# A change to a kernel

A Trainium2 kernel in Tile for eight cores. Each change is traced through the code before it is run; then its result is given, and at the end why.

## The inputs

From the reference program:

~~~python
kernel_name = 'mk_metaformer_d1_conv_nchw512_d042e2'
~~~

The reference program's inputs, by name, type and shape, before any split over the cores:

~~~text
x: bfloat16 [8, 512, 32, 32]
L0_conv_Wq: bfloat16 [512, 512]
L0_conv_bq: bfloat16 [512]
L0_conv_Wk: bfloat16 [512, 512]
L0_conv_bk: bfloat16 [512]
L0_conv_Wv: bfloat16 [512, 512]
L0_conv_bv: bfloat16 [512]
L0_conv_Wo: bfloat16 [512, 512]
L0_conv_bo: bfloat16 [512]
L0_ffn_gate_weight: bfloat16 [512, 16]
L0_ffn_w1: bfloat16 [16, 512, 512]
L0_ffn_b1: bfloat16 [16, 512]
L0_ffn_w2: bfloat16 [16, 512, 512]
L0_ffn_b2: bfloat16 [16, 512]
~~~

## The kernel

This version passes the check below.

~~~python
import contextlib
import numpy as np
import concourse.bass as bass
import concourse.tile as tile
from concourse import mybir
from concourse.libnrt import PhysicalAddress, get_dma_mask_from_physical, logical_to_physical_core_id
F32 = mybir.dt.float32
BF = mybir.dt.bfloat16
I32 = mybir.dt.int32
U32 = mybir.dt.uint32
I16 = mybir.dt.int16
ACT = mybir.ActivationFunctionType
ALU = mybir.AluOpType
AX = mybir.AxisListType.X
ET = mybir.EngineType
C, N, H, D, E, K = 512, 1024, 8, 64, 16, 128
def input_shard_spec():
    return {"x": (("core_a", "core_b", "hbm"), None, None, None)}
def _consts():
    i = np.arange(128)
    f = np.zeros((128, 130), np.float32)
    f[:, 0:128] = np.eye(128)
    f[:, 128] = i // 16 + 1
    f[:, 129] = i
    a = np.zeros((128, 512), np.float32)
    a[:, 0:128] = np.eye(128)
    a[:, 128:256] = i[:, None] < i[None, :]
    a[:, 256:384] = (i[:, None] % 16) == (i[None, :] % 16)
    a[:, 384:512] = i[None, :]
    return f, (a.view(np.uint32) >> 16).astype(np.int16)
def kernel(tc: tile.TileContext, ins: dict, outs: list) -> None:
    nc = tc.nc
    pe, act, dve, pool, sp = nc.tensor, nc.scalar, nc.vector, nc.gpsimd, nc.sync
    x_d = ins["x"].rearrange("b (k p) h w -> p (b k) (h w)", p=128)
    Wd = {n: ins["L0_conv_W" + n].rearrange("(k p) c -> p k c", p=128) for n in "qkvo"}
    col = lambda ap: ap.rearrange("(k p) -> p k", p=128)
    out_d = outs[0].rearrange("r (k p) h w -> p k r (h w)", p=128)
    w1_d = ins["L0_ffn_w1"].rearrange("e (k p) f -> p e k f", p=128)
    w2_d = ins["L0_ffn_w2"].rearrange("e (k p) f -> p e k f", p=128)
    cf, cb16 = _consts()
    constf_d = nc.inline_tensor(cf, name="kconstf")
    constb_d = nc.inline_tensor(cb16, name="kconstb")
    acc = [nc.dram_tensor(f"acc{j}", [N, 256], BF, kind="Internal") for j in range(2)]
    z_dram = nc.dram_tensor("z_rows", [N, C + 2 * E], I16, kind="Internal")
    with (
        tc.tile_pool(name="keep", bufs=1) as keep,
        tc.tile_pool(name="wts", bufs=15) as wts,
        tc.tile_pool(name="small", bufs=2) as small,
        tc.tile_pool(name="zz", bufs=3) as zz,
    ):
        act.preload_act_table_set("natural_log_exp_and_others")
        xs = keep.tile([128, 4, N], BF, name="xs", tag="ht0")
        Wraw = {}
        WoR = keep.tile([128, 4, C], BF, name="WoR")
        half = lambda h: slice(h * 512, h * 512 + 512)
        for k in range(4):
            (sp if k % 2 == 0 else act).dma_start(out=xs[:, k, half(0)], in_=x_d[:, k, half(0)])
        cb16t = keep.tile([128, 512], I16, name="cb16")
        pool.dma_start(out=cb16t[:], in_=constb_d[:, :])
        cst = keep.tile([128, 130], F32, name="cst")
        pool.dma_start(out=cst[:], in_=constf_d[:, :])
        identf = cst[:, 0:128]
        ones = keep.tile([128, 128], BF, name="ones")
        dve.memset(ones[:], 1.0)
        wsrc = keep.tile([128, 512], BF, name="wsrc")
        dve.memset(wsrc[:], 0.0)
        onesn = keep.tile([128, 128], BF, name="onesn")
        dve.memset(onesn[:], 1.0 / C)
        eps6 = keep.tile([128, 1], F32, name="eps6")
        dve.memset(eps6[:], 1e-6)
        eps5 = keep.tile([128, 1], F32, name="eps5")
        dve.memset(eps5[:], 1e-5)
        row0 = keep.tile([128, 128], BF, name="row0")
        brow = keep.tile([128, C], BF, name="brow")
        b1p = keep.tile([128, C], BF, name="b1p")
        b2p = keep.tile([128, C], BF, name="b2p")
        dve.memset(row0[:], 0.0)
        dve.memset(row0[0:1, :], 1.0)
        for tz in (brow, b1p, b2p):
            dve.memset(tz[:], 0.0)
        bcols = keep.tile([128, 4, 4], BF, name="bcols")
        for i, n in enumerate("qkvo"):
            pool.dma_start(out=bcols[:, i, :], in_=col(ins["L0_conv_b" + n]))
        bkf = keep.tile([128, 1], F32, name="bkf")
        pool.tensor_copy(out=bkf[:], in_=bcols[:, 1, 0:1])
        bocol, bvcol = bcols[:, 3, :], bcols[:, 2, :]
        pool.dma_start(out=brow[0:1, :], in_=ins["L0_conv_bo"].rearrange("(o f) -> o f", o=1))
        gw = keep.tile([128, 4, E], BF, name="gw")
        pool.dma_start(out=gw[:], in_=ins["L0_ffn_gate_weight"].rearrange("(k p) e -> p k e", p=128))
        pool.dma_start(out=b1p[0:E, :], in_=ins["L0_ffn_b1"][:, :])
        pool.dma_start(out=b2p[0:E, :], in_=ins["L0_ffn_b2"][:, :])
        tokio = keep.tile([128, N], I16, name="tokio")
        pool.iota(tokio[:], pattern=[[1, N]], base=0, channel_multiplier=0)
        cb = cb16t[:].bitcast(BF)
        ident, triu, bmat, iota128 = cb[:, 0:128], cb[:, 128:256], cb[:, 256:384], cb[:, 384:512]
        jcol, pcol = cst[:, 128:129], cst[:, 129:130]
        rc = keep.tile([128, 8, 2], BF, name="rc")
        OT = keep.tile([128, 4, N], BF, name="OT", tag="ht1")
        WoT = keep.tile([128, 4, C], BF, name="WoT")
        Wg = keep.tile([128, 4, 2, E], BF, name="Wg")
        rden = keep.tile([128, H, 8], F32, name="rden")
        b1c = keep.tile([128, 4, E], F32, name="b1c")
        bcol = keep.tile([128, 4], F32, name="bcol")
        bc2 = keep.tile([128, 4, 2], BF, name="bc2")
        gsum = keep.tile([128, 2, E], F32, name="gsum")
        mv = keep.tile([128, 8, 2], F32, name="mv")
        rs = keep.tile([128, 8], F32, name="rs")
        nmr = keep.tile([128, 8], F32, name="nmr")
        lgs = keep.tile([128, 8, E], F32, name="lgs")
        zt = keep.tile([128, 256], BF, name="zt")
        dve.memset(zt[:], 0.0)
        def warm_pe(n, ps, lhs=None, cols=512, tag="mm"):
            wp = ps.tile([128, cols], F32, name="wp", tag=tag)
            for _ in range(n):
                l = ones[:] if lhs is None else lhs
                pe.matmul(wp[0:l.shape[1], :], l, wsrc[:, 0:cols], start=True, stop=True)
        def token_tile(t, ps_t, ps_l):
            tp = ps_t.tile([128, C], F32, name="tp", tag="mm")
            ts = slice(t * 128, t * 128 + 128)
            pe.matmul(tp[:], row0[:], brow[:], start=True, stop=False, skip_group_check=True)
            for k in range(4):
                pe.matmul(tp[:], OT[:, k, ts], WoT[:, k, :], start=False, stop=False, skip_group_check=True)
            for k in range(4):
                pe.matmul(tp[:, k * 128:k * 128 + 128], xs[:, k, ts], ident, start=False, stop=k == 3, skip_group_check=True)
            lg = ps_l.tile([128, E], F32, name="lg", tag="mm")
            for k in range(4):
                pe.matmul(lg[:], xs[:, k, ts], gw[:, k, :], start=k == 0, stop=False)
                pe.matmul(lg[:], OT[:, k, ts], Wg[:, k, 0, :], start=False, stop=False)
                pe.matmul(lg[:], OT[:, k, ts], Wg[:, k, 1, :], start=False, stop=k == 3)
            st = small.tile([128, 6], F32, name="st")
            dve.bn_stats(out=st[:], in_=tp[:])
            dve.bn_aggr(out=mv[:, t, :], in_=st[:])
            dve.tensor_copy(out=lgs[:, t, :], in_=lg[:])
            lnv = small.tile([128, 1], F32, name="lnv")
            act.activation(lnv[:], mv[:, t, 1:2], ACT.Ln, bias=eps5[:])
            act.activation(rs[:, t:t + 1], lnv[:], ACT.Exp, scale=-0.5)
            z = zz.tile([128, C], BF, name="z")
            dve.tensor_scalar(out=z[:], in0=tp[:], scalar1=mv[:, t, 0:1], scalar2=rs[:, t:t + 1], op0=ALU.subtract, op1=ALU.mult)
            sp.dma_start(out=z_dram[t * 128:t * 128 + 128, 0:C], in_=z[:].bitcast(I16))
        with (
            tc.tile_pool(name="att", bufs=1) as att,
            tc.tile_pool(name="pp", bufs=5) as pp,
            tc.psum_pool(name="ps_sc", bufs=2) as ps_sc,
            tc.psum_pool(name="ps_av", bufs=1) as ps_av,
            tc.psum_pool(name="ps_mm", bufs=2) as ps_mm,
        ):
            WT = {"o": WoT}
            Wraw["o"] = WoR
            for n in "kqvo":
                if n != "o":
                    Wraw[n] = att.tile([128, 4, C], BF, name="Wr" + n)
                    WT[n] = att.tile([128, 4, C], BF, name="WT" + n)
                sp.dma_start(out=Wraw[n][:], in_=Wd[n])
                if n == "k":
                    sp.dma_start(out=xs[:, :, half(1)], in_=x_d[:, :, half(1)])
            w1s = []
            for e in range(E):
                w = wts.tile([128, 4, C], BF, name=f"w1_{e}", tag="w")
                sp.dma_start(out=w[:], in_=w1_d[:, e])
                w1s.append(w)
            for j in range(2):
                sp.dma_start(out=acc[j][:, :].rearrange("(t p) c -> p t c", p=128), in_=zt[:].unsqueeze(1).to_broadcast([128, 8, 256]))
            xn = att.tile([128, 4, N], BF, name="xn")
            sq = att.tile([128, 4, N], BF, name="sq", tag="big")
            qT = att.tile([128, 4, N], BF, name="qT")
            kp = [att.tile([128, 4, N], BF, name=f"kp{j}") for j in range(2)]
            va = att.tile([128, 8, H, 65], BF, name="va")
            pool.memset(kp[0][64:128, :, :], 0.0)
            pool.memset(kp[1][0:64, :, :], 0.0)
            pool.memset(va[:], 1.0)
            me, m2, rstd, mr = {}, {}, {}, {}
            def stats(h):
                s = half(h)
                me[h] = ps_sc.tile([128, 2, 512], F32, name="me", tag="sc")
                for k in range(4):
                    if k % 2:
                        act.activation(sq[:, k, s], xs[:, k, s], ACT.Square)
                    else:
                        dve.tensor_mul(out=sq[:, k, s], in0=xs[:, k, s], in1=xs[:, k, s])
                for k in range(4):
                    pe.matmul(me[h][:, 0, :], onesn[:], xs[:, k, s], start=k == 0, stop=k == 3)
                for k in (0, 2, 1, 3):
                    pe.matmul(me[h][:, 1, :], onesn[:], sq[:, k, s], start=k == 0, stop=k == 3)
            def var(h):
                m2[h] = att.tile([128, 512], F32, name="m2", bufs=2)
                act.activation(m2[h][:], me[h][:, 0, :], ACT.Square)
                dve.tensor_sub(out=m2[h][:], in0=me[h][:, 1, :], in1=m2[h][:])
            def lnvar(h):
                act.activation(m2[h][:], m2[h][:], ACT.Ln, bias=eps6[:])
            def rstd_(h):
                rstd[h] = att.tile([128, 512], BF, name="rstd", bufs=2)
                act.activation(rstd[h][:], m2[h][:], ACT.Exp, scale=-0.5)
            def normalise(h):
                s = half(h)
                mr[h] = att.tile([128, 512], BF, name="mr", bufs=2)
                dve.tensor_mul(out=mr[h][:], in0=me[h][:, 0, :], in1=rstd[h][:])
                for k in range(4):
                    dve.tensor_tensor(out=xn[:, k, s], in0=xs[:, k, s], in1=rstd[h][:], op=ALU.mult)
                    dve.tensor_tensor(out=xn[:, k, s], in0=xn[:, k, s], in1=mr[h][:], op=ALU.subtract)
            def transpose_c(n, c, eng):
                ps = ps_mm.tile([128, C], BF, name="wtp", tag="mm")
                for o in range(4):
                    pe.transpose(ps[:, o * 128:o * 128 + 128], Wraw[n][:, o, c * 128:c * 128 + 128], ident)
                if eng is act:
                    act.copy(out=WT[n][:, c, :], in_=ps[:])
                else:
                    dve.tensor_copy(out=WT[n][:, c, :], in_=ps[:])
            def transpose_w(n, eng):
                for c in range(4):
                    transpose_c(n, c, eng)
            Otok = att.tile([128, 8, C], BF, name="Otok", tag="big")
            def proj_q(m, h):
                s = slice(h * 512, h * 512 + 512)
                ps = ps_mm.tile([128, 512], F32, name="qp", tag="mm")
                for k in range(4):
                    pe.matmul(ps[:], WT["q"][:, k, m * 128:m * 128 + 128], xn[:, k, s], start=k == 0, stop=k == 3)
                dve.tensor_scalar(out=qT[:, m, s], in0=ps[:], scalar1=bcols[:, 0, m:m + 1], scalar2=None, op0=ALU.add)
            def proj_k(m, h, eng=None):
                s = slice(h * 512, h * 512 + 512)
                ps = ps_mm.tile([128, 512], F32, name="kps", tag="mm")
                for k in range(4):
                    pe.matmul(ps[:], WT["k"][:, k, m * 128:m * 128 + 128], xn[:, k, s], start=k == 0, stop=k == 3)
                for j in range(2):
                    r = slice(j * 64, j * 64 + 64)
                    if j and eng is act:
                        act.activation(kp[j][r, m, s], ps[r, :], ACT.Identity, bias=bkf[r, :])
                        continue
                    dve.tensor_scalar(out=kp[j][r, m, s], in0=ps[r, :], scalar1=bcols[r, 1, m:m + 1], scalar2=None, op0=ALU.add)
            def proj_v(t):
                ps = ps_mm.tile([128, 512], F32, name="vps", tag="mm")
                for k in range(4):
                    pe.matmul(ps[:], xn[:, k, t * 128:t * 128 + 128], WT["v"][:, k, :], start=k == 0, stop=k == 3)
                dve.tensor_copy(out=va[:, t, :, 0:64], in_=ps[:].rearrange("p (h d) -> p h d", h=H))
            def scores(g, m, t):
                sc = ps_sc.tile([128, 2, 512], F32, name="sc", tag="sc")
                for j in range(2):
                    pe.matmul(sc[:, j, :], kp[j][:, m, t * 128:t * 128 + 128], qT[:, m, g * 512:g * 512 + 512], start=True, stop=True)
                p = pp.tile([128, 2, 512], BF, name="p", tag="p")
                act.activation(p[:], sc[:], ACT.Exp, scale=D ** -0.5)
                return p
            av = {}
            def attend(g, m, t, p):
                if t == 0:
                    for j in range(2):
                        av[j] = ps_av.tile([128, 4, 65], F32, name=f"av{j}", tag=f"av{j}")
                for j in range(2):
                    for q in range(4):
                        pe.matmul(av[j][:, q, :], p[:, j, q * 128:q * 128 + 128], va[:, t, 2 * m + j, :],
                                  start=t == 0 and q == 0, stop=t == 7, skip_group_check=True)
                if t == 7:
                    for j in range(2):
                        h = 2 * m + j
                        rd = rden[:, h, g * 4:g * 4 + 4]
                        dve.reciprocal(out=rd, in_=av[j][:, :, 64])
                        dve.tensor_tensor(out=Otok[:, g * 4:g * 4 + 4, h * 64:h * 64 + 64], in0=av[j][:, :, 0:64],
                                          in1=rd.unsqueeze(2).to_broadcast([128, 4, 64]), op=ALU.mult)
            def transpose_o(g, m):
                ps = ps_mm.tile([128, 512], BF, name="otp", tag="mm")
                for q in range(4):
                    pe.transpose(ps[:, q * 128:q * 128 + 128], Otok[:, g * 4 + q, m * 128:m * 128 + 128], ident)
                dve.tensor_copy(out=OT[:, m, g * 512:g * 512 + 512], in_=ps[:])
            def gate_consts():
                ps = ps_mm.tile([128, 4, E], F32, name="wgp", tag="mm")
                for c in range(4):
                    for o in range(4):
                        pe.matmul(ps[:, c, :], WoR[:, o, c * 128:c * 128 + 128], gw[:, o, :], start=o == 0, stop=o == 3)
                dve.tensor_copy(out=Wg[:, :, 0, :], in_=ps[:])
                dve.tensor_sub(out=Wg[:, :, 1, :], in0=ps[:], in1=Wg[:, :, 0, :])
                ps = ps_mm.tile([128, 4, 128], BF, name="b1t", tag="mm")
                for f in range(4):
                    pe.transpose(ps[:, f, :], b1p[:, f * 128:f * 128 + 128], ident)
                dve.tensor_copy(out=b1c[:], in_=ps[:, :, 0:E])
            def bias_consts():
                ps = ps_mm.tile([128, 4], F32, name="bcp", tag="mm")
                for mm_ in range(4):
                    for c in range(4):
                        pe.matmul(ps[:, mm_:mm_ + 1], WoT[:, c, mm_ * 128:mm_ * 128 + 128], bvcol[:, c:c + 1], start=c == 0, stop=c == 3)
                dve.tensor_add(out=bcol[:], in0=ps[:], in1=bocol)
                ps = ps_mm.tile([1, C], F32, name="brp", tag="mm")
                for c in range(4):
                    pe.matmul(ps[:], bvcol[:, c:c + 1], WoT[:, c, :], start=c == 0, stop=c == 3)
                dve.tensor_add(out=brow[0:1, :], in0=ps[:], in1=brow[0:1, :])
                dve.tensor_copy(out=bc2[:, :, 0], in_=bcol[:])
                dve.tensor_sub(out=bc2[:, :, 1], in0=bcol[:], in1=bc2[:, :, 0])
            def gate_sums():
                gs = ps_mm.tile([128, 2, E], F32, name="gsp", tag="mm")
                for c in range(4):
                    pe.matmul(gs[:, 0, :], ones[:], gw[:, c, :], start=c == 0, stop=c == 3)
                for c in range(4):
                    for w in range(2):
                        pe.matmul(gs[:, 1, :], bc2[:, c, w:w + 1].to_broadcast([128, 128]), gw[:, c, :],
                                  start=c == 0 and w == 0, stop=c == 3 and w == 1)
                dve.tensor_copy(out=gsum[:], in_=gs[:])
            def route_consts():
                dve.tensor_copy(out=rc[:, :, 0], in_=pcol.to_broadcast([128, 8]))
                for t in range(8):
                    pool.memset(rc[:, t, 1:2], 128.0 * t)
            extra = {}
            at = lambda g, m, t, f, *a: extra.setdefault((g, m, t), []).append((f, a))
            for t in range(8):
                at(0, 0, t, proj_v, t)
            for m in range(3):
                at(0, m, 3, proj_k, m + 1, 0)
                at(0, m, 5, proj_q, m + 1, 0)
                at(0, m, 6, proj_k, m + 1, 1)
            at(0, 1, 1, transpose_w, "o", dve)
            at(0, 2, 1, gate_consts)
            at(0, 2, 2, bias_consts)
            at(0, 3, 1, gate_sums)
            at(0, 3, 2, route_consts)
            at(0, 3, 5, proj_q, 0, 1)
            at(1, 0, 0, transpose_o, 0, 3)
            for m in range(3):
                at(0, m + 1, 1, transpose_o, 0, m)
                at(1, m, 4, proj_q, m + 1, 1)
                at(1, m + 1, 1, transpose_o, 1, m)
            for t in range(4):
                at(1, t, 2, token_tile, t, ps_mm, ps_mm)
            with tc.manual_schedule(engines={ET.PE, ET.Activation, ET.DVE}):
                warm = lambda n: warm_pe(n, ps_av, cols=256, tag="av0")
                warm(14)
                stats(0)
                var(0)
                warm(4)
                for c in range(4):
                    transpose_c("k", c, dve)
                    warm(2)
                lnvar(0)
                rstd_(0)
                stats(1)
                normalise(0)
                for c in range(4):
                    transpose_c("q", c, act)
                    warm(2)
                var(1)
                lnvar(1)
                proj_k(0, 0, act)
                proj_q(0, 0)
                rstd_(1)
                units = [(g, m, t) for g in range(2) for m in range(4) for t in range(8)]
                ahead = [scores(*u) for u in units[:2]]
                transpose_w("v", dve)
                normalise(1)
            proj_k(0, 1)
            for i, u in enumerate(units):
                if u[:2] == (0, 0):
                    proj_v(u[2])
                attend(*u, ahead.pop(0))
                if i + 2 < len(units):
                    ahead.append(scores(*units[i + 2]))
                for f, a in extra.get(u, ()):
                    if f is not proj_v:
                        f(*a)
            transpose_o(1, 3)
        with tc.tile_pool(name="mid", bufs=1) as mid:
            tT = mid.tile([128, 4, N], BF, name="tT")
            YB = mid.tile([128, E, 256], BF, name="YB")
            G = mid.tile([128, N], BF, name="G")
            posm = mid.tile([128, E, 8], BF, name="posm")
            lo = mid.tile([128, 1], F32, name="lo")
            w2x = contextlib.ExitStack()
            w2p = w2x.enter_context(tc.tile_pool(name="w2p", bufs=1))
            w2as = []
            for e in range(E):
                w = w2p.tile([128, 4, 256], BF, name=f"w2a_{e}")
                sp.dma_start(out=w[:], in_=w2_d[:, e, :, 0:256])
                w2as.append(w)
            with (
                tc.tile_pool(name="srch", bufs=1) as srch,
                tc.psum_pool(name="ps_t", bufs=4) as ps_t,
                tc.psum_pool(name="ps_m", bufs=3) as ps_m,
            ):
                aff = srch.tile([128, 8, E], F32, name="aff")
                affT = mid.tile([128, N], F32, name="affT")
                for t in range(4, 8):
                    token_tile(t, ps_t, ps_m)
                rps = {}
                def resid_mm(i):
                    k, s = i // 2, half(i % 2)
                    rps[i] = ps_t.tile([128, 512], F32, name="ttp", tag="mm")
                    for c in range(4):
                        pe.matmul(rps[i][:], WoT[:, c, k * 128:k * 128 + 128], OT[:, c, s], start=c == 0, stop=False)
                    pe.matmul(rps[i][:], ident, xs[:, k, s], start=False, stop=True)
                def resid_evac(i):
                    k, s = i // 2, half(i % 2)
                    act.activation(tT[:, k, s], rps[i][:], ACT.Identity, bias=bcol[:, k:k + 1])
                onesf = srch.tile([128, 128], F32, name="onesf")
                pool.memset(onesf[:], 1.0)
                order = tc.manual_schedule(engines={ET.PE, ET.Activation, ET.DVE})
                order.__enter__()
                resid_mm(0)
                resid_mm(1)
                thr = srch.tile([128, 1], F32, name="thr0")
                dve.memset(lo[:], 0.0)
                dve.tensor_scalar_mul(out=thr[:], in0=jcol, scalar1=1.0 / 8)
                g3 = lambda ap: ap.unsqueeze(1).to_broadcast([128, 8, E])
                t3 = lambda ap: ap.unsqueeze(2).to_broadcast([128, 8, E])
                la = srch.tile([128, 8, E], F32, name="la")
                lb = srch.tile([128, 8, E], F32, name="lb")
                dve.tensor_tensor(out=la[:], in0=g3(gsum[:, 0, :]), in1=t3(mv[:, :, 0]), op=ALU.mult)
                dve.tensor_tensor(out=la[:], in0=g3(gsum[:, 1, :]), in1=la[:], op=ALU.subtract)
                dve.tensor_tensor(out=la[:], in0=lgs[:], in1=la[:], op=ALU.add)
                dve.tensor_tensor(out=lb[:], in0=la[:], in1=t3(rs[:]), op=ALU.mult)
                mx = srch.tile([128, 8], F32, name="mx")
                dve.tensor_reduce(out=mx[:], in_=lb[:], axis=AX, op=ALU.max)
                dve.tensor_tensor(out=la[:], in0=lb[:], in1=t3(mx[:]), op=ALU.subtract)
                act.activation(lb[:], la[:], ACT.Exp)
                resid_evac(0)
                dve.tensor_reduce(out=mx[:], in_=lb[:], axis=AX, op=ALU.add)
                dve.reciprocal(out=mx[:], in_=mx[:])
                dve.tensor_tensor(out=aff[:], in0=lb[:], in1=t3(mx[:]), op=ALU.mult)
                sp.dma_start(out=z_dram[:, C:C + 2 * E].rearrange("(t p) c -> p t c", p=128), in_=aff[:].bitcast(I16))
                affr = srch.tile([128, 8, 8, E], F32, name="affr")
                for q in range(4):
                    dve.tensor_copy(out=affr[:, 2 * q:2 * q + 2], in_=aff[:, 2 * q:2 * q + 2].unsqueeze(2).to_broadcast([128, 2, 8, E]))
                for hh in range(2):
                    ps = ps_m.tile([128, 512], F32, name="afp", tag="mm")
                    for q in range(4):
                        pe.transpose(ps[:, q * 128:q * 128 + 128], affr[:, hh * 4 + q].rearrange("p j e -> p (j e)"), identf)
                    if hh:
                        act.copy(out=affT[:, hh * 512:hh * 512 + 512], in_=ps[:])
                    else:
                        dve.tensor_copy(out=affT[:, hh * 512:hh * 512 + 512], in_=ps[:])
                junk = srch.tile([128, 512], BF, name="junk")
                junk2 = srch.tile([128, 512], BF, name="junk2")
                ROUNDS = 7
                for it in range(ROUNDS):
                    step, nstep = 8.0 ** -(it + 1), 8.0 ** -(it + 2)
                    cnt = small.tile([128, 1], F32, name="cnt")
                    sgn = small.tile([128, 1], F32, name="sgn")
                    dve.tensor_scalar(out=junk[:], in0=affT[:, 0:512], scalar1=thr[:], scalar2=256.0 - K, op0=ALU.is_ge, op1=ALU.add, accum_out=cnt[:])
                    act.activation(junk2[:], affT[:, 512:1024], ACT.Sign, bias=thr[:], scale=-1.0, accum_out=sgn[:])
                    ind = small.tile([128, 1], BF, name="ind")
                    dve.scalar_tensor_tensor(out=ind[:], in0=cnt[:], scalar=2.0, in1=sgn[:], op0=ALU.mult, op1=ALU.is_ge)
                    ps = ps_m.tile([128, 1], F32, name="np", tag="mm")
                    pe.matmul(ps[:], bmat, ind[:], start=True, stop=True)
                    if it < 6:
                        resid_mm(it + 2)
                    resid_evac(it + 1)
                    if it + 1 < ROUNDS:
                        base = small.tile([128, 1], F32, name="base")
                        dve.scalar_tensor_tensor(out=base[:], in0=jcol, scalar=nstep, in1=lo[:], op0=ALU.mult, op1=ALU.add)
                        thr = srch.tile([128, 1], F32, name=f"thr{it + 1}")
                        dve.scalar_tensor_tensor(out=thr[:], in0=ps[:], scalar=step, in1=base[:], op0=ALU.mult, op1=ALU.add)
                    lo2 = srch.tile([128, 1], F32, name=f"lo{it}")
                    dve.scalar_tensor_tensor(out=lo2[:], in0=ps[:], scalar=step, in1=lo[:], op0=ALU.mult, op1=ALU.add)
                    lo = lo2
                dl = srch.tile([128, E], F32, name="dl")
                dve.tensor_scalar(out=dl[:], in0=identf[:, 0:E], scalar1=lo[:], scalar2=None, op0=ALU.mult)
                tb = ps_m.tile([128, E], F32, name="tb", tag="mm")
                pe.matmul(tb[:], onesf[:], dl[:], start=True, stop=True)
                warm_pe(2, ps_m)
                mask = srch.tile([128, 8, E], BF, name="mask")
                dve.tensor_tensor(out=mask[:], in0=aff[:], in1=g3(tb[:]), op=ALU.is_ge)
                pps = ps_m.tile([128, 8, E], F32, name="pps", tag="mm")
                pe.matmul(pps[:], triu, mask[:], start=True, stop=False, skip_group_check=True)
                for t in range(7):
                    pe.matmul(pps[:, t + 1:8, :], ones[:], mask[:, t:t + 1, :].to_broadcast([128, 7 - t, E]), start=False, stop=t == 6, skip_group_check=True)
                warm_pe(4, ps_m)
                nmask = srch.tile([128, 8, E], F32, name="nmask")
                dve.tensor_scalar(out=nmask[:], in0=mask[:], scalar1=-512.0, scalar2=512.0, op0=ALU.mult, op1=ALU.add)
                dve.tensor_tensor(out=posm[:].rearrange("p e t -> p t e"), in0=pps[:], in1=nmask[:], op=ALU.add)
                order.__exit__(None, None, None)
            idxf = mid.tile([128, E], F32, name="idxf")
            idxi = mid.tile([128, E], I32, name="idxi")
            gate = mid.tile([128, E], F32, name="gate")
            hts = [keep.tile([128, 8, 4, 128], BF, name=f"ht{i}", tag=f"ht{i}") for i in range(2)]
            ht = lambda e, f: hts[e // 8][:, e % 8, f, :]
            w2bs = []
            with (
                tc.tile_pool(name="ff", bufs=3) as ff,
                tc.psum_pool(name="ps_i", bufs=2) as ps_i,
                tc.psum_pool(name="ps_x", bufs=2) as ps_x,
                tc.psum_pool(name="ps_h", bufs=2) as ps_h,
                tc.psum_pool(name="ps_y", bufs=2) as ps_y,
            ):
                xgs = {}
                def route(e):
                    oh = ff.tile([128, 8, 128], BF, name="oh")
                    dve.tensor_tensor(out=oh[:], in0=iota128.unsqueeze(1).to_broadcast([128, 8, 128]),
                                      in1=posm[:, e, :].unsqueeze(2).to_broadcast([128, 8, 128]), op=ALU.is_equal)
                    ip = ps_i.tile([128, 2], F32, name="ip")
                    for t in range(8):
                        pe.matmul(ip[:], oh[:, t, :], rc[:, t, :], start=t == 0, stop=t == 7)
                    dve.tensor_reduce(out=idxf[:, e:e + 1], in_=ip[:], axis=AX, op=ALU.add)
                    dve.tensor_copy(out=idxi[:, e:e + 1], in_=idxf[:, e:e + 1])
                    xg = ff.tile([128, C + 2 * E], I16, name="xg", bufs=5)
                    pool.indirect_dma_start(out=xg[:], out_offset=None, in_=z_dram[:, :],
                                            in_offset=bass.IndirectOffsetOnAxis(ap=idxi[:, e:e + 1].bitcast(U32), axis=0))
                    xgs[e] = xg
                for e in range(0, E, 2):
                    w = wts.tile([128, 2, 4, 256], BF, name=f"w2b_{e}", tag="w")
                    for i in range(2):
                        sp.dma_start(out=w[:, i], in_=w2_d[:, e + i, :, 256:512])
                        w2bs.append(w[:, i])
                def ffn(e):
                    xg = xgs.pop(e)
                    xp = ps_x.tile([128, 4, 128], BF, name="xp")
                    for c in range(4):
                        pe.transpose(xp[:, c, :], xg[:, c * 128:c * 128 + 128].bitcast(BF), ident)
                    xgT = ff.tile([128, 4, 128], BF, name="xgT")
                    dve.tensor_copy(out=xgT[:], in_=xp[:])
                    dve.tensor_copy(out=gate[:, e:e + 1], in_=xg[:, C + 2 * e:C + 2 * e + 2].bitcast(F32))
                    hp = ps_h.tile([128, 4, 128], F32, name="hp", tag="hp")
                    for f in range(4):
                        for c in range(4):
                            pe.matmul(hp[:, f, :], w1s[e][:, c, f * 128:f * 128 + 128], xgT[:, c, :], start=c == 0, stop=c == 3)
                        act.activation(ht(e, f), hp[:, f, :], ACT.Gelu_apprx_tanh, bias=b1c[:, f, e:e + 1])
                def second_a(e):
                    yp = ps_y.tile([128, 256], F32, name="yp")
                    for f in range(4):
                        pe.matmul(yp[:], ht(e, f), w2as[e][:, f, :], start=f == 0, stop=f == 3)
                    YA = ff.tile([128, 256], BF, name="YA", bufs=4)
                    act.mul(out=YA[:], in_=yp[:], mul=gate[:, e:e + 1])
                    pool.indirect_dma_start(out=acc[e % 2][:, :], out_offset=bass.IndirectOffsetOnAxis(ap=idxi[:, e:e + 1].bitcast(U32), axis=0),
                                            in_=YA[:], in_offset=None, compute_op=ALU.add)
                with tc.manual_schedule(engines={ET.PE, ET.DVE}):
                    for e in range(3):
                        route(e)
                        warm_pe(4, ps_h, tag="hp")
                for e in range(E):
                    if e + 3 < E:
                        route(e + 3)
                    ffn(e)
                    second_a(e)
                    if e == 10:
                        dve.scalar_tensor_tensor(out=G[:], in0=affT[:], scalar=lo[:], in1=affT[:], op0=ALU.is_ge, op1=ALU.mult)
            w2x.close()
            with (
                tc.tile_pool(name="oo", bufs=8) as oo,
                tc.tile_pool(name="ld", bufs=1) as ld,
                tc.psum_pool(name="ps_z", bufs=3) as ps_z,
                tc.psum_pool(name="ps_o", bufs=4) as ps_o,
            ):
                land = ld.tile([128, 8, 7, 512], BF, name="land")
                rb = [ld.tile([128, 8, 256], BF, name=f"rb{j}") for j in range(2)]
                for hh in range(2):
                    for j in range(2):
                        (sp if j else act).dma_start(out=rb[j][:, hh * 4:hh * 4 + 4, :], in_=acc[j][hh * 512:hh * 512 + 512, :].rearrange("(t p) c -> p t c", p=128))
                Ss = []
                for e in range(0, E, 2):
                    S = wts.tile([128, 2, N], BF, name=f"S{e}", tag="w")
                    Ss.append(S)
                for e in range(E):
                    yp = ps_z.tile([128, 256], F32, name="yb")
                    for f in range(4):
                        pe.matmul(yp[:], ht(e, f), w2bs[e][:, f, :], start=f == 0, stop=f == 3)
                    act.mul(out=YB[:, e, :], in_=yp[:], mul=gate[:, e:e + 1])
                    dve.tensor_scalar(out=Ss[e // 2][:, e % 2, :], in0=tokio[:], scalar1=idxf[:, e:e + 1], scalar2=None, op0=ALU.is_equal)
                pieces, where = [], []
                for a in range(2):
                    for hh in range(2):
                        for k in (2 * a, 2 * a + 1):
                            s = slice(hh * 512, hh * 512 + 512)
                            ks = slice(k * 128, k * 128 + 128)
                            kl = slice(k % 2 * 128, k % 2 * 128 + 128)
                            ps = ps_o.tile([128, 512], F32, name="op")
                            pe.matmul(ps[:], b2p[:, ks], G[:, s], start=True, stop=False, skip_group_check=True)
                            if a == 0:
                                for q in range(4):
                                    for j in range(2):
                                        pe.matmul(ps[:, q * 128:q * 128 + 128], rb[j][:, hh * 4 + q, kl], ident, start=False, stop=q == 3 and j == 1, skip_group_check=True)
                            else:
                                for e in range(E):
                                    pe.matmul(ps[:], YB[:, e, kl], Ss[e // 2][:, e % 2, s], start=False, stop=e == E - 1, skip_group_check=True)
                            o = oo.tile([128, 512], BF, name="o")
                            dve.tensor_add(out=o[:], in0=ps[:], in1=tT[:, k, s])
                            pieces.append(o)
                            where.append((k, s))
                with tc.collective(replica_groups=[list(range(8))], shared_outs=[land[:]], sems=8) as cc:
                    for arm in tc.SwitchCoreId([ET.Pool], n=128):
                        rank = arm.logical % 8
                        base = arm.logical - rank
                        phys = lambda lg_: logical_to_physical_core_id(lg_, arm.node_id_4)
                        for i in range(8):
                            k, s = where[i]
                            if rank:
                                pa = PhysicalAddress.from_phys(phys(base), node_id=arm.node_id_4)
                                cc.remote_dma(land[:, i, rank - 1, :], pieces[i][:], remote_sem=cc.sems[i], pid=pa.pnc,
                                              routing_id=pa.rid, dma_engine_mask=get_dma_mask_from_physical(phys(base + rank), phys(base)))
                            else:
                                if i == 0:
                                    cc.wait_entry_barrier(synchronizes=[land[:]])
                                inc = sum(bin(get_dma_mask_from_physical(phys(base + r), phys(base))).count("1") for r in range(1, 8))
                                cc.wait_inc(cc.sems[i], inc, acquire=[land[:, i]])
                                pool.dma_start(out=out_d[:, k, 0, s], in_=pieces[i][:])
                                pool.dma_start(out=out_d[:, k, 1:8, s], in_=land[:, i])
~~~

## The check

Each version is built for the chip and then run in the instruction-level simulator with its race detector on. The run must end, and the outputs must be finite and agree with the reference within bounds. A version can fail by a data race, a semaphore race, a deadlock, NaN or inf, wrong values, a read of memory that it has not written, or a refusal by the build. The simulator fills memory that was never written with NaN and refuses most reads of bytes that still belong to an earlier tile. Tile gives a tile its slot at its first write; tiles of one tag take their slots in the order in which the code first writes them, while other ready work may be reordered; a deadlock over slots is found when the kernel is built. The race detector takes semaphore waits and drains, with what follows from them, as order. Queue order serves between TensorE's matmuls and transposes, except in the row-tile case below; on another engine it does not order a compute instruction's write after an earlier compute instruction's read, whatever the distance. It also counts as data races, when nothing orders them, two engines on one PSUM bank and 32-partition quadrant, reads included; two matmuls from different row tiles of one tiling mode into one bank and quadrant; and two Pool instructions in which different Q7 cores both read or both write the same 16 partitions, the cores being counted from each operand's start partition. A wait on an engine's compute instruction covers its earlier compute instructions. Most reads of SBUF or PSUM bytes last written under another tensor's name are refused, padding included.

## Change 1, to the kernel above

~~~diff
--- before.py
+++ after.py
@@ -114,29 +114,45 @@
             for _ in range(n):
                 l = ones[:] if lhs is None else lhs
                 pe.matmul(wp[0:l.shape[1], :], l, wsrc[:, 0:cols], start=True, stop=True)
-        def token_tile(t, ps_t, ps_l):
-            tp = ps_t.tile([128, C], F32, name="tp", tag="mm")
-            ts = slice(t * 128, t * 128 + 128)
-            pe.matmul(tp[:], row0[:], brow[:], start=True, stop=False, skip_group_check=True)
-            for k in range(4):
-                pe.matmul(tp[:], OT[:, k, ts], WoT[:, k, :], start=False, stop=False, skip_group_check=True)
-            for k in range(4):
-                pe.matmul(tp[:, k * 128:k * 128 + 128], xs[:, k, ts], ident, start=False, stop=k == 3, skip_group_check=True)
-            lg = ps_l.tile([128, E], F32, name="lg", tag="mm")
-            for k in range(4):
-                pe.matmul(lg[:], xs[:, k, ts], gw[:, k, :], start=k == 0, stop=False)
-                pe.matmul(lg[:], OT[:, k, ts], Wg[:, k, 0, :], start=False, stop=False)
-                pe.matmul(lg[:], OT[:, k, ts], Wg[:, k, 1, :], start=False, stop=k == 3)
+        tsl = lambda t: slice(t * 128, t * 128 + 128)
+        def tok_mm(tp, t, cs, first, last):
+            if first:
+                pe.matmul(tp, row0[:], brow[:], start=True, stop=False, skip_group_check=True)
+                for k in range(4):
+                    pe.matmul(tp[:, k * 128:k * 128 + 128], xs[:, k, tsl(t)], ident, start=False, stop=False, skip_group_check=True)
+            for c in cs:
+                pe.matmul(tp, OT[:, c, tsl(t)], WoT[:, c, :], start=False, stop=last and c == cs[-1], skip_group_check=True)
+        def logit_mm(lg, t, cs, first, last, clear):
+            if first:
+                for k in range(4):
+                    pe.matmul(lg, xs[:, k, tsl(t)], gw[:, k, :], start=clear and k == 0, stop=False, skip_group_check=True)
+            for c in cs:
+                for w in range(2):
+                    pe.matmul(lg, OT[:, c, tsl(t)], Wg[:, c, w, :], start=False, stop=last and c == cs[-1] and w == 1, skip_group_check=True)
+        def tok_stats(tp, t):
             st = small.tile([128, 6], F32, name="st")
-            dve.bn_stats(out=st[:], in_=tp[:])
+            dve.bn_stats(out=st[:], in_=tp)
             dve.bn_aggr(out=mv[:, t, :], in_=st[:])
+        def tok_rs(a, b):
+            lnv = small.tile([128, 4], F32, name="lnv")
+            act.activation(lnv[:, 0:b - a], mv[:, a:b, 1], ACT.Ln, bias=eps5[:])
+            act.activation(rs[:, a:b], lnv[:, 0:b - a], ACT.Exp, scale=-0.5)
+        def tok_z(tp, t, eng):
+            z = zz.tile([128, C], BF, name="z")
+            if eng is act:
+                act.activation(z[:], tp, ACT.Identity, bias=nmr[:, t:t + 1], scale=rs[:, t:t + 1])
+            else:
+                dve.tensor_scalar(out=z[:], in0=tp, scalar1=mv[:, t, 0:1], scalar2=rs[:, t:t + 1], op0=ALU.subtract, op1=ALU.mult)
+            sp.dma_start(out=z_dram[t * 128:t * 128 + 128, 0:C], in_=z[:].bitcast(I16))
+        def token_tile(t, ps):
+            tp = ps.tile([128, C], F32, name="tp", tag="mm")
+            lg = ps.tile([128, E], F32, name="lg", tag="mm")
+            tok_mm(tp[:], t, (0, 1, 2, 3), True, True)
+            logit_mm(lg[:], t, (0, 1, 2, 3), True, True, True)
+            tok_stats(tp[:], t)
             dve.tensor_copy(out=lgs[:, t, :], in_=lg[:])
-            lnv = small.tile([128, 1], F32, name="lnv")
-            act.activation(lnv[:], mv[:, t, 1:2], ACT.Ln, bias=eps5[:])
-            act.activation(rs[:, t:t + 1], lnv[:], ACT.Exp, scale=-0.5)
-            z = zz.tile([128, C], BF, name="z")
-            dve.tensor_scalar(out=z[:], in0=tp[:], scalar1=mv[:, t, 0:1], scalar2=rs[:, t:t + 1], op0=ALU.subtract, op1=ALU.mult)
-            sp.dma_start(out=z_dram[t * 128:t * 128 + 128, 0:C], in_=z[:].bitcast(I16))
+            tok_rs(t, t + 1)
+            tok_z(tp[:], t, dve)
         with (
             tc.tile_pool(name="att", bufs=1) as att,
             tc.tile_pool(name="pp", bufs=5) as pp,
@@ -165,9 +181,11 @@
             qT = att.tile([128, 4, N], BF, name="qT")
             kp = [att.tile([128, 4, N], BF, name=f"kp{j}") for j in range(2)]
             va = att.tile([128, 8, H, 65], BF, name="va")
-            pool.memset(kp[0][64:128, :, :], 0.0)
-            pool.memset(kp[1][0:64, :, :], 0.0)
-            pool.memset(va[:], 1.0)
+            for m in range(4):
+                pool.memset(kp[0][64:128, m, :], 0.0)
+                pool.memset(kp[1][0:64, m, :], 0.0)
+                if m == 0:
+                    pool.memset(va[:, :, :, 64:65], 1.0)
             me, m2, rstd, mr = {}, {}, {}, {}
             def stats(h):
                 s = half(h)
@@ -315,7 +333,17 @@
                 at(1, m, 4, proj_q, m + 1, 1)
                 at(1, m + 1, 1, transpose_o, 1, m)
             for t in range(4):
-                at(1, t, 2, token_tile, t, ps_mm, ps_mm)
+                at(1, min(t, 2), 2 if t < 3 else 6, token_tile, t, ps_mm)
+            late = {}
+            def late_tile(t):
+                if t < 6:
+                    late[t] = ps_mm.tile([128, C], F32, name="tp", tag="mm")[:]
+                elif t == 6:
+                    pair = ps_sc.tile([128, 2, C], F32, name="tp67", tag="sc")
+                    late[6], late[7] = pair[:, 0, :], pair[:, 1, :]
+                tok_mm(late[t], t, (0, 1, 2), True, False)
+            for t in range(4, 8):
+                at(1, 3, t if t > 4 else 3, late_tile, t)
             with tc.manual_schedule(engines={ET.PE, ET.Activation, ET.DVE}):
                 warm = lambda n: warm_pe(n, ps_av, cols=256, tag="av0")
                 warm(14)
@@ -331,15 +359,17 @@
                 normalise(0)
                 for c in range(4):
                     transpose_c("q", c, act)
-                    warm(2)
+                    warm(1)
                 var(1)
-                lnvar(1)
+                for c in range(4):
+                    transpose_c("v", c, act)
+                    if c == 1:
+                        lnvar(1)
                 proj_k(0, 0, act)
                 proj_q(0, 0)
                 rstd_(1)
                 units = [(g, m, t) for g in range(2) for m in range(4) for t in range(8)]
                 ahead = [scores(*u) for u in units[:2]]
-                transpose_w("v", dve)
                 normalise(1)
             proj_k(0, 1)
             for i, u in enumerate(units):
@@ -351,7 +381,24 @@
                 for f, a in extra.get(u, ()):
                     if f is not proj_v:
                         f(*a)
-            transpose_o(1, 3)
+            with tc.manual_schedule(engines={ET.PE, ET.Activation, ET.DVE}):
+                last = ps_sc.tile([128, 2, 512], F32, name="last", tag="sc")
+                lg, otp = last[:, 0, 0:4 * E].rearrange("p (t e) -> p t e", e=E), last[:, 1, :].bitcast(BF)
+                for t in range(4):
+                    logit_mm(lg[:, t, :], t + 4, (0, 1, 2), True, False, t == 0)
+                for q in range(4):
+                    pe.transpose(otp[:, q * 128:q * 128 + 128], Otok[:, 4 + q, 384:512], ident)
+                dve.tensor_copy(out=OT[:, 3, 512:1024], in_=otp[:, 0:512])
+                for t in range(4, 8):
+                    tok_mm(late[t], t, (3,), False, True)
+                    tok_stats(late[t], t)
+                for t in range(4):
+                    logit_mm(lg[:, t, :], t + 4, (3,), False, True, False)
+                tok_rs(4, 8)
+                dve.tensor_copy(out=lgs[:, 4:8, :], in_=lg)
+                dve.scalar_tensor_tensor(out=nmr[:, 4:8], in0=mv[:, 4:8, 0], scalar=-1.0, in1=rs[:, 4:8], op0=ALU.mult, op1=ALU.mult)
+            for t in range(4, 8):
+                tok_z(late[t], t, act)
         with tc.tile_pool(name="mid", bufs=1) as mid:
             tT = mid.tile([128, 4, N], BF, name="tT")
             YB = mid.tile([128, E, 256], BF, name="YB")
@@ -372,8 +419,6 @@
             ):
                 aff = srch.tile([128, 8, E], F32, name="aff")
                 affT = mid.tile([128, N], F32, name="affT")
-                for t in range(4, 8):
-                    token_tile(t, ps_t, ps_m)
                 rps = {}
                 def resid_mm(i):
                     k, s = i // 2, half(i % 2)
@@ -524,7 +569,7 @@
                     ffn(e)
                     second_a(e)
                     if e == 10:
-                        dve.scalar_tensor_tensor(out=G[:], in0=affT[:], scalar=lo[:], in1=affT[:], op0=ALU.is_ge, op1=ALU.mult)
+                        pool.scalar_tensor_tensor(out=G[:], in0=affT[:], scalar=lo[:], in1=affT[:], op0=ALU.is_ge, op1=ALU.mult)
             w2x.close()
             with (
                 tc.tile_pool(name="oo", bufs=8) as oo,
~~~

### Trace

1. The diff, in order:
   - `token_tile` is split into `tok_mm`, `logit_mm`, `tok_stats`, `tok_rs` and `tok_z`. They touch `ps_mm` tag "mm", `lnv` (now [128,4]), `nmr` and `z`.
   - The memsets of `kp` go per `m`, and `va` is set only in column 64.
   - `token_tile` is rescheduled, and `late_tile` is added for tokens 4 to 7 (two "mm" slots, one "sc" slot).
   - The start block has fewer `warm`, and the "v" transposes move earlier, evacuated by ACT.
   - `transpose_o(1, 3)` gives way to a manual block with tile `last` (tag "sc"), then four `tok_z` on ACT.
   - The `token_tile` loop under `mid` is removed.
   - `G` is computed by Pool.

2. `tok_mm`. Its first matmul, `pe.matmul(tp, row0[:], brow[:], start=True...)`, writes all 512 fp32 columns of 128 partitions, one whole bank. The bits are cleared and then set everywhere, and the identity and OT matmuls add. Before, OT came first and x second; the sum has the same terms. `stop` falls on `c == cs[-1]` when `last` holds. For late tiles it falls in the second call, with `cs=(3,)`. All nine terms are present.

3. Slots of "mm" (`bufs=2`). `token_tile` takes `tp` and then `lg`, first written in that order, both freed by DVE reads. For t = 0, 1, 2, 3 the keys are (1,0,2), (1,1,2), (1,2,2) and (1,2,6). `late_tile` keys are (1,3,3), (1,3,5), (1,3,6) and (1,3,7). Does any "mm" tile follow late[4] and late[5], which hold both slots to the end? The last three `proj_q` for g=1 sit at (1,0..2,4), the last `transpose_o(1,2)` at (1,3,1), and `transpose_o(1,3)` now uses `last`. None follows, so no wait on a held slot exists.

4. Slots of "sc" (`bufs=2`, two banks each). At unit (1,3,5), i = 61 and i+2 = 63 is the last `scores`. At (1,3,6) `late_tile(6)` writes `pair`, which takes the slot of scores 62, freed by its Exp. `late[7]` is the other half of the pair. `last` then takes the slot of scores 63, freed by its Exp, which the final `attend` needs anyway. `pair` stays live with `last`, two tiles in two slots. Nothing asks for a third.

5. Data for late tiles. `late_tile` reads OT columns from 512 on for c = 0, 1, 2, written by `transpose_o(1,0)` at (1,1,1), `(1,1)` at (1,2,1) and `(1,2)` at (1,3,1). The first use is at (1,3,3), after them all. Early tiles need `transpose_o(0,3)`, at (1,0,0), before (1,0,2). `brow`, `WoT` and `Wg` date from g = 0.

6. Accumulation bits in `last`. Four logit groups share bank 0 of the tile, at columns 0:16, 16:32, 32:48 and 48:64. Could a start wipe a neighbour? `start=clear and k == 0` with `t == 0` issues one start, the first matmul into that bank. Groups 1 to 3 find clear bits and overwrite, as the Trainium skill's PSUM page allows for disjoint columns. In the second pass, c = 3 adds where bits are set. The transposes, which clear bits, go to `last[:, 1, :]`, the second bank. The partial sums survive.

7. `otp` is `last[:, 1, :].bitcast(BF)`, 1024 bf16 columns, of which 0:512 are written by four 128-wide unit-step transposes and read by `otp[:, 0:512]`. Pairs are aligned words and nothing unwritten is read. `Otok[:, 4 + q, 384:512]` holds heads 6 and 7 of g = 1, written by the last `attend`. This equals the old `transpose_o(1, 3)`.

8. Engine orders in the new manual block. PE: logits, transposes, c = 3 matmuls, c = 3 logits. DVE: OT copy, four stats, `lgs` copy, `nmr`. ACT: Ln, Exp. OT copy waits on transposes; PE c = 3 waits on OT copy; ACT waits on `mv`; `nmr` waits on `rs`. Each wait points to something earlier or on an engine not blocked by it. No cycle. PE writes late[t+1] while DVE reads late[t], but late[6] and late[7] are different banks and late[4], late[5] are separate tiles. `lgs` reads bank 0 after PE's tracked writes.

9. `tok_z` on ACT computes `rs*tp + nmr` with `nmr = -mean*rs`, equal to (tp − mean)·rs. `nmr` was declared before and never written; now columns 4:8 are written by DVE and read only for t = 4..7. `mv[:, a:b, 1]` and `lnv[:, 0:b - a]` have equal widths. `zz` has three slots, and the fourth z waits for the first store. All eight rows of `mv`, `rs` and `lgs` are filled before the `la` chain.

10. Memsets. `attend` reads `va[:, t, 2m+j, :]`, 65 columns: 0:64 come from `proj_v(t)` for t = 0..7, all heads, and 64 from the memset. For `kp`, m = 0..3 covers what the whole memset did. Complete; the halves written by `proj_k` lie on other partitions.

11. Start block. `me[0]` and `me[1]` hold both "sc" slots. The second `scores` needs a free "sc" slot: that of `me[1]`, freed by `normalise(1)`, or that of the first `scores`, freed by its Exp. Is `normalise(1)` behind PE work after that score? Formerly DVE copies of the "v" transposes stood between. Now the DVE queue before `normalise(1)` holds the bias adds of `proj_k(0,0)` and `proj_q(0,0)`, whose matmuls precede the scores on PE. `rstd_(1)` on ACT precedes the Exps. `lnvar(1)` sits between ACT copies and waits on `var(1)`'s DVE subtract, which waits on `stats(1)` and `normalise(0)`, not on "v". The "wtp" tiles of "q" and "v" cycle through two "mm" slots with ACT draining them. The new order asks for fewer cross waits than the old.

12. `G` on Pool: `G`, `affT` and `lo` are all SBUF, so the PSUM ban is untouched. `lo` comes from pool `srch`, read after that pool closes; its release depends on every accessor, Pool's included. Pool has no manual order here and only DMAs nearby, so `G` can run once `lo` and `affT` are ready. PE reads `G` through a tracked wait. Does Pool take `scalar_tensor_tensor` with `is_ge`? The Trainium skill does not say; this remains the only open legality point.

13. The removed loop in `mid` wrote `tp` and `lg` from `ps_t` and `ps_m`; the residual tiles there have only more room. The PSUM they reuse waits for `tok_z` on ACT, which precedes the `order` block. No wait is lost.

14. Weighing: no fault was found. The riskiest new access is the shared logit bank in `last`, closed by `t == 0` as the only clear. A smaller doubt is the Pool form of the `G` operation. The forecast is a pass.

Verdict before the run: it passes the check (chance of passing: 80 in 100).

### Result

The version was refused by the build.

~~~text
ValueError: I-2851: Engine Pool is invalid for TensorScalarPtr instruction. Must be DVE. A scalar_tensor_tensor runs only on the Vector engine (DVE), and the compiler refuses the program. Use nc.vector.scalar_tensor_tensor
~~~

## Trying a fix

Step 12 left open whether Pool takes `scalar_tensor_tensor`, and step 14 still forecast a pass. The `ValueError` I-2851 settles it: Pool is invalid for `TensorScalarPtr`. Only the `G` line does this. It must return to `dve`, the engine of every other such call; the rest stays.

~~~diff
--- before.py
+++ after.py
@@ -570,5 +570,5 @@
                     second_a(e)
                     if e == 10:
-                        pool.scalar_tensor_tensor(out=G[:], in0=affT[:], scalar=lo[:], in1=affT[:], op0=ALU.is_ge, op1=ALU.mult)
+                        dve.scalar_tensor_tensor(out=G[:], in0=affT[:], scalar=lo[:], in1=affT[:], op0=ALU.is_ge, op1=ALU.mult)
             w2x.close()
             with (
~~~

The `G` line is again the one that passed before the change, with the same operands and place, so I-2851 cannot recur. It adds no tile and no space. The risk is a second fault behind the refusal, in the manual block around `last` or the `late` tiles. Their slots, accumulation bits and engine orders hold when recounted, so a pass is likely. Chance of passing: 85 in 100.

The patched version passed the check.

The pass confirms that the engine of the `G` line was the fault, and that nothing else in change 1 fails this check; the patched version was not run on a chip. The patch cures the fault and adds no order of its own. It gives up the move of `G` to Pool and keeps the rest, whose hunks no run tested one by one.

## Why change 1 failed

The deciding rule comes from the build's message: this two-operation form exists on the Vector engine alone. The refusal depends on the engine and the instruction; shapes, memory and schedule play no part. All operands of the `G` line lie in SBUF, so the PSUM ban for GpSimd is not what fires.

On a chip. The build refuses this version, so no program exists and nothing reaches a chip.

The trace in hindsight. Step 12 reached the exact line and asked the right question, "Does Pool take `scalar_tensor_tensor` with `is_ge`?". It then left it open, and step 14 shrank it to "a smaller doubt". An engine move with no support was thus counted as likely legal.

The printed code gave a hint, not proof. Every `scalar_tensor_tensor` in the passing kernel is on `dve`, and Pool's only compute instructions there are `memset`, `iota` and `tensor_copy`, beside its DMAs and the collective. The change to `G` was the only new kind of Pool instruction in the diff, so it deserved the top rank among the risks, above the logit bank.

The counts in steps 3, 4 and 6 hold on recount, and the patched version keeps those lines.

To carry over. When a compute instruction moves to another engine, check that the engine accepts that instruction form at all, separately from memory access and ordering; `scalar_tensor_tensor` belongs on the Vector engine only, by the build's message.
